# A change to a kernel

A Trainium2 kernel in raw Bass. Each change is traced through the code before it is run; then its result is given, and at the end why.

## The inputs

From the reference program:

~~~python
kernel_name = 'mk_gnn_resnorm_d4_gnn_r64_8df693'
~~~

The reference program's inputs, by name, type and shape:

~~~text
x: float32 [100000, 64]
src: int32 [25000]
dst: int32 [25000]
edge_attr_16: float32 [25000, 16]
edge_weight: float32 [25000]
L0_gnn_W1: float32 [64, 80]
L0_gnn_W2: float32 [64, 64]
L0_gnn_attn: float32 [128]
L0_gnn_bias: float32 [64]
L1_gnn_W_phys: float32 [64, 64]
L1_gnn_W_neur: float32 [64, 64]
L1_gnn_att_w: float32 [128]
L1_gnn_channel_fusion: float32 []
L1_gnn_mlp_w1: float32 [128, 64]
L1_gnn_mlp_b1: float32 [128]
L1_gnn_mlp_w2: float32 [64, 128]
L1_gnn_mlp_b2: float32 [64]
L1_gnn_ln1_g: float32 [64]
L1_gnn_ln1_b: float32 [64]
L1_gnn_ln2_g: float32 [64]
L1_gnn_ln2_b: float32 [64]
L2_gnn_W: float32 [64, 64]
L2_gnn_b: float32 [64]
~~~

## The kernel

This version passes the check below. Parts that the changes do not touch are left out, as marked.

~~~python
import concourse.bass as bass
from concourse import mybir
from contextlib import ExitStack
fp32 = mybir.dt.float32
i32 = mybir.dt.int32
ALU = mybir.AluOpType
ACT = mybir.ActivationFunctionType
AX = mybir.AxisListType
def gnn_resnorm_kernel(nc, x, src, dst, edge_attr, edge_weight, W1, W2, attn, bias0, W_phys, W_neur, att_w,
                       fusion, mlp_w1, mlp_b1, mlp_w2, mlp_b2, ln1_g, ln1_b, ln2_g, ln2_b, L2_W, L2_b, out):
    N, D = x.shape
    E, DE = edge_attr.shape
    HID = mlp_w1.shape[0]
    P = 125
    TC = E // P
    GC = 8
    NG = TC // GC
    Q = GC // 2
    EW = Q * P
    QB = TC // 2
    GE = GC * P
    NB = 1024
    NBLK = -(-N // NB)
    RW = 136
    NL = 3
# ... lines 26 to 34 left out
    GROUPS = range(NG)
    def dram(name, shape):
        return nc.dram_tensor(name, shape, fp32).ap()
# ... lines 38 to 45 left out
    with ctx:
# ... lines 47 to 49 left out
        def S(name):
            if name not in names:
                names[name] = ctx.enter_context(nc.semaphore(name))
            return names[name]
# ... lines 54 to 57 left out
        rdst, rsrc, rmisc = rr[:, :, 0:D], rr[:, :, D:2 * D], rr[:, :, 2 * D:RW]
# ... lines 59 to 64 left out
        msg = [wk[:, 2 * GE + 1024 * j:2 * GE + 1024 * j + 1024] for j in range(2)]
        rec = [wk[:, 2 * GE + 2048 + GC * RW * j:2 * GE + 2048 + GC * RW * (j + 1)] for j in range(2)]
        w_ = [wk[:, 512 * j:512 * j + 512] for j in range(12)]
        LANES = range(NL)
        b_x1, b_h, b_s = ([sb(f"{n}{l}", [128, 512]) for l in LANES] for n in ("b_x1", "b_h", "b_s"))
        b_gl = [sb(f"b_gl{l}", [128, 1024]) for l in LANES]
        e_a, e_b, e_c, e_d, q_a, q_b = (sb(n, [128, 512]) for n in ("e_a", "e_b", "e_c", "e_d", "q_a", "q_b"))
        ring = [e_b, e_c, e_d]
# ... lines 73 to 91 left out
        src_i, dst_i, dpos_i, rank_i, sfin_i = (sb(n, [128, TC], i32) for n in ("src_i", "dst_i", "dpos_i", "rank_i", "sfin_i"))
        spos_i, fidx_i, dps_i = src_i, dst_i, dpos_i
# ... lines 94 to 104 left out
        sdot, vsum, rs_c = (sb(n, [P, 2, GC]) for n in ("sdot", "vsum", "rs_c"))
        r5c = sb("r5c", [P, TC])
        r6c = r5c
# ... lines 108 to 123 left out
        e0, e1 = bank(6), bank(7)
        def col(v, n=128):
            return vec[0:n, v:v + 1]
        def bc(a, d):
            return a.unsqueeze(2).broadcast_to((a.shape[0], a.shape[1], d))
        def t3(a, c=GC):
            return a.rearrange("p (c d) -> p c d", c=c)
        def row8(r):
            return rowc[0:P, r, :].unsqueeze(1).broadcast_to((P, GC, D))
        def grp(a, g):
            return a[:, g * GC:g * GC + GC]
        def play(*programs):
            at = [(next(p), j) for j, p in enumerate(programs)]
            live = {j: t for t, j in at if t is not None}
            while live:
                j = min(live, key=lambda k: (live[k], k))
                t = next(programs[j], None)
                if t is None:
# ... lines 142 to 150 stand in the diff
                name, eng, us, *rest = part.split()
                mark = {c: [r[1:] for r in rest if r[0] == c] for c in "+-<"}
                prev = mark["<"][0].split(",") if mark["<"] else [steps[-1][0]] if steps else []
                steps.append((name, eng, float(us), mark["+"], mark["-"], [(key, p, 0.0) for p in prev] + list(deps.get(name, ()))))
# ... lines 155 to 172 stand in the diff
        for m in range(2):
            unit(("sm", m), 0, "add dve .5;t pe .8 +e0;copy dve .45 -e0;max dve .75;" + HOPS_ + ";wt pe 2 +e0 +e1;wc dve 1.6 -e0 -e1" +
                 (";wt2 pe 1.2 +e1;wc2 dve 1.4 -e1" if m else ""),
# ... lines 176 to 189 stand in the diff
            layer, g = n // NG, n % NG
            two = None if n < 2 else ("dst", n - NG - 2) if NG + 2 <= n < 2 * NG + 2 else ("main", n - 2)
            done = "a" if two and two[0] == "dst" else "sum"
            deps = {k: list(v) for k, v in deps.items()}
            if two:
                after = list(after) + [(two, done, 0)]
                deps.setdefault("same", []).append((two, done, EDGES_IN))
            if layer != 1:
                one = ("main", n - 1)
                if g:
# ... lines 200 to 263 stand in the diff
            in_turn("main", layer * NG, layer * NG + NG)
# ... lines 265 to 270 stand in the diff
        uses = {"e0": [], "e1": []}
        held = []
        on = {}
        def use(b, t):
            return sorted(uses[b]).index(t)
# ... lines 276 to 285 left out
        def make_plan():
            free = dict(START)
            spare = {"e0": START["pe"], "e1": START["pe"]}
            lane_free, x_free, last, lane_of = [START["pe"] for _ in LANES], [-1e9 for _ in LANES], [None for _ in LANES], {}
            end, at_, jobs = {}, {k: {} for k in order}, [[] for _ in LANES]
            on.update({k: {} for k in order})
            left, then, ready = {}, {}, {}
# ... lines 293 to 330 left out
            while any(opened.values()):
                best = None
                for eng, steps_ in opened.items():
# ... lines 334 to 337 left out
                    wait = max(GRACE, SAME_TABLE) if eng == "act" else GRACE
# ... lines 339 to 343 left out
                _, engs, us, takes, gives, _ = units[key]["steps"][name]
                on[key][name] = eng
                if "|" not in engs:
                    us = us * slow(eng, t) + switch(eng, name)
                if eng == "act":
                    table[0] = TABLES.get(name, table[0])
# ... lines 350 to 356 stand in the diff
                end[key, name] = done + .1
                for r in takes:
                    if r == "lane":
# ... lines 360 to 396 left out
        at, jobs = make_plan()
# ... lines 398 to 406 left out
        def ringed(n):
            return S(f"ringed{n % 3}"), 128 * (n // 3 + 1)
        steps = [0]
# ... lines 410 to 832 left out
            nc.vector.tensor_copy(grp(score, g), e0[0:P, 0:GC]).then_inc(S("e0_free"), 1)
# ... lines 834 to 912 left out
            nc.vector.tensor_reduce(vsum[:, 1, :], t3(q_a[0:P, :]), AX.X, ALU.add).then_inc(S("src_var"), 1)
# ... lines 914 to 943 left out
        def prep_dve(dve, t, k, vc):
            step = [0]
            def own(ins):
                step[0] = stepped(ins)
            def ready():
                dve.wait_ge(S("dve_step"), step[0])
# ... lines 950 to 970 left out
            nc.vector.tensor_copy(vc[0:P + 2, :], e0[0:P + 2, 0:TC]).then_inc(S("e0_free"), 1)
# ... lines 972 to 990 left out
            nc.vector.tensor_copy(rflags[:, 0:2, :].rearrange("d f c -> d (f c)"), e0[0:D, 0:2 * TC]).then_inc(S("e0_free"), 1)
# ... lines 992 to 1019 left out
        def softmax_pe(pe, t, m):
# ... lines 1021 to 1028 left out
            for j, (step, arrays) in enumerate((("wt", (m1, m2)),) if m == 0 else (("wt", (m1, m2)), ("wt2", (m1, m2)))):
# ... lines 1030 to 1032 left out
                if j == 0:
                    pe.wait_ge(S("e0_free"), use("e0", t[step]))
# ... lines 1035 to 1045 left out
        def softmax_dve(dve, t, m):
            step = [0]
            def own(ins):
                step[0] = stepped(ins)
                dve.wait_ge(S("dve_step"), step[0])
            def rowscan(k, flags, start, op0, op1):
# ... lines 1052 to 1059 left out
                dve.wait_ge(S("e1_free"), use("e1", t[f"hop{k % 4}a"]) + 1)
                dve.drain().then_inc(S("hop_rows"), 1)
# ... lines 1062 to 1067 stand in the diff
            settled(dve)
            nc.vector.tensor_tensor(score[:, :], score[:, :], r5c[:, :], ALU.add).then_inc(S("scored"), 1)
            yield t["copy"]
            dve.wait_ge(S("sm_scores_ps"), m + 1)
            nc.vector.tensor_copy(sc_b, e0[0:QB, 0:2 * P]).then_inc(S("e0_free"), 1)
            yield t["max"]
            dve.wait_ge(S("e0_free"), use("e0", t["t"]) + 1)
# ... lines 1075 to 1082 left out
            dve.wait_ge(S("e1_free"), use("e1", t["hop0b"]) + 1)
# ... lines 1084 to 1142 left out
            nc.vector.tensor_copy(alpha[:, 1, :], e0[0:P, 0:TC]).then_inc(S("e0_free"), 1)
# ... lines 1144 to 1262 left out
        def main2_dve(dve, n, t):
            g = n - 2 * NG
            yield t["msg"]
            message(dve, n, rdst, disd, g)
            yield t["same"]
            same_of(dve, n, vcs, g)
            a = rdst[0:P, GC * g:GC * g + GC, :]
            yield t["cen"]
            nc.vector.tensor_tensor(a, a, row8(R_C2), ALU.add).then_inc(S("dst_centred"), 1)
            yield t["var"]
            dve.wait_ge(S("dst_sq"), NG + g + 1)
            nc.vector.tensor_reduce(vsum[:, 0, :], t3(e_d[0:P, :]), AX.X, ALU.add).then_inc(S("dst_var"), 1)
            yield t["nrm"]
            dve.wait_ge(S("dst_rstd"), NG + g + 1)
            k = stepped(nc.vector.reciprocal(sdot[:, 0, :], rs_c[:, 0, :]))
            nc.vector.tensor_tensor(a, a, bc(rs_c[:, 0, :], D), ALU.mult).then_inc(S("x3_none"), 1)
            dve.wait_ge(S("dve_step"), k)
            nc.vector.tensor_tensor(grp(r6c, g), sdot[:, 0, :], grp(r6c, g), ALU.mult)
            yield t["out"]
            dve.wait_ge(S("agg_rows"), n - NG + 1)
            dve.wait_ge(*gathered(2, g))
            uu = t3((q_a, q_b)[g % 2][0:P, :])
            nc.vector.tensor_tensor(uu, t3(e1[0:P, :]), rsrc[0:P, GC * g:GC * g + GC, :], ALU.add).then_inc(S("e1_free"), 1)
            dve.wait_ge(S("e1_free"), use("e1", t["rows"]) + 1)
            nc.vector.tensor_tensor(uu, uu, row8(R_C2), ALU.add).then_inc(S("src_centred"), 1)
            yield t["v"]
            dve.wait_ge(S("src_sq"), NG + g + 1)
            nc.vector.tensor_reduce(vsum[:, 1, :], t3(ring[g % 2][0:P, :]), AX.X, ALU.add).then_inc(S("src_var"), 1)
            yield t["fin"]
            dve.wait_ge(S("src_rstd"), NG + g + 1)
            nc.vector.tensor_tensor(rsrc[0:P, GC * g:GC * g + GC, :], uu, bc(rs_c[:, 1, :], D), ALU.mult).then_inc(S("x3_src"), 1)
        def main2_act(act, n, t):
# ... lines 1295 to 1299 left out
            nc.scalar.activation(t3(e_d[0:P, :]), rdst[0:P, GC * g:GC * g + GC, :], ACT.Square).then_inc(S("dst_sq"), 1)
# ... lines 1301 to 1309 left out
            nc.scalar.activation(ring[g % 2][0:P, :], (q_a, q_b)[g % 2][0:P, :], ACT.Square).then_inc(S("src_sq"), 1)
            yield t["rs"]
            act.wait_ge(S("src_var"), NG + g + 1)
            nc.scalar.activation(rs_c[:, 1, :], vsum[:, 1, :], ACT.Abs_reciprocal_sqrt, bias=col(EPSV, P),
                                 scale=1.0 / D).then_inc(S("src_rstd"), 1)
        def main2_sp(sp, n, t):
            g = n - 2 * NG
# ... lines 1317 to 1329 stand in the diff
            yield t["msg"]
            message(dve, n, rdst, rmisc[0:P, :, 0], g)
            yield t["same"]
            same_of(dve, n, vcs, g)
            yield t["out"]
            dve.wait_ge(S("agg_rows"), n - NG + 1)
            uu = t3((q_a, q_b)[g % 2][0:P, :])
# ... lines 1337 to 1353 stand in the diff
                                 scale=1.0 / D).then_inc(S("src_rstd"), 1)
# ... lines 1355 to 1361 stand in the diff
            return a[o:o + 2 * FLAT].rearrange("(f p l) -> p f l", f=4, l=128)
        def f3(a):
# ... lines 1364 to 1367 left out
        def ix_hop_pe(pe, t, k, a):
            yield t
            pe.wait_ge(S("ix_swap"), k + 1)
            pe.wait_ge(S("e1_free"), use("e1", t))
# ... lines 1372 to 1383 left out
        def index_sp(sp):
# ... lines 1385 to 1387 left out
            sp.dma_start(sfl.bitcast(i32)[0:full, :], src[0:full * 256].rearrange("(p f) -> p f", f=256)).then_inc(S("ix_in"), 16)
            sp.dma_start(sfl.bitcast(i32)[full:full + 1, 0:E - full * 256], src[full * 256:E].rearrange("(o f) -> o f", o=1)).then_inc(
# ... lines 1390 to 1393 left out
            sp.dma_start(d[:, 0:128], dst[0:FLAT // 2].rearrange("(p f) -> p f", f=128)).then_inc(S("ix_in"), 16)
            sp.dma_start(d[0:rows_, 128:256], dst[FLAT // 2:FLAT // 2 + rows_ * 128].rearrange("(p f) -> p f", f=128)).then_inc(
                S("ix_in"), 16)
            sp.dma_start(d[rows_:rows_ + 1, 128:128 + over - rows_ * 128],
                         dst[FLAT // 2 + rows_ * 128:E].rearrange("(o f) -> o f", o=1)).then_inc(S("ix_in"), 16)
            sp.dma_start(sc_b.bitcast(i32).rearrange("q (h p) -> q h p", h=2), src.rearrange("(h q p) -> q h p", h=2, q=QB)).then_inc(
# ... lines 1400 to 1410 stand in the diff
            yield IX["join"] - 3
            sp.wait_ge(S("list_st"), 64)
            sp.dma_start(f3(w_[5][:, 256:512]), flat(slist, 1)).then_inc(S("ix_b"), 16)
# ... lines 1414 to 1420 stand in the diff
            yield IX["keys"] + 4
            sp.wait_ge(S("keys_st"), 48)
# ... lines 1423 to 1437 stand in the diff
            yield at["sm", 1]["add"] - 15
            sp.dma_start(br3(ew_b), edge_weight.rearrange("(h q p) -> q h p", h=2, q=QB)).then_inc(S("ew_in"), 16)
        def index_dve(dve):
            clk, step = [IX["sort1"]], [0]
# ... lines 1442 to 1450 left out
            def ready():
                dve.wait_ge(S("dve_step"), step[0])
# ... lines 1453 to 1461 left out
            def cp(o, a):
                ready()
                own(nc.vector.tensor_copy(o, a))
# ... lines 1465 to 1473 left out
            def sort(a, b, tmp, dt):
                yield tick(dt)
                ts(b, a, sgn[:, 0:1], None, ALU.mult)
                a, b = b, a
                for lg in range(1, 9):
                    for s in range(lg - 1, -1, -1):
                        yield from stage(a, b, 1 << s, dt, s == lg - 1)
                        a, b = b, a
                for m in range(7):
                    yield tick(dt)
                    ts(b, a, sgn[:, m + 1:m + 2], None, ALU.mult)
                    a, b = b, a
                    for bit in range(m, 4, -1):
                        d = 1 << bit
                        yield tick(2 * dt)
                        ready()
                        for q in range(0, 128, 2 * d):
                            nc.vector.tensor_copy(tmp[q:q + d, :], a[q + d:q + 2 * d, :])
                            ins = nc.vector.tensor_scalar(tmp[q + d:q + 2 * d, :], a[q:q + d, :], -1.0, None, ALU.mult)
                        own(ins)
                        yield tick(dt)
                        stt(b, a, sgn[:, 3 + bit:4 + bit], tmp, ALU.mult, ALU.min)
                        yield tick(dt)
                        ts(a, b, sgn[:, 3 + bit:4 + bit], None, ALU.mult)
                    yield tick(dt)
                    ready()
                    own(nc.vector.transpose(b, a))
                    a, b = b, a
                    for bit in range(min(m, 4), -1, -1):
                        yield from stage(a, b, 1 << bit, dt)
                        a, b = b, a
                    yield tick(dt)
                    ready()
                    own(nc.vector.transpose(b, a))
                    a, b = b, a
                    for s in range(7, -1, -1):
                        yield from stage(a, b, 1 << s, dt)
                        a, b = b, a
                return a
# ... lines 1513 to 1523 left out
            def undo_stage(a, b, j, m, done=None):
# ... lines 1525 to 1536 left out
                if done:
                    ready()
                    nc.vector.nop().then_inc(S(done), 1)
# ... lines 1540 to 1564 left out
            ts(gi, sf, float(HALF), None, ALU.is_ge)
# ... lines 1566 to 1572 stand in the diff
            yield tick(0.5)
            ts(ei, bits, FLAT - 1, None, ALU.bitwise_and)
            cp(w_[11][:, 256:512], ei)
# ... lines 1576 to 1586 left out
            ts(kf, kf, -1.0, HALF - 1.0, ALU.mult, ALU.add)
# ... lines 1588 to 1594 stand in the diff
            ts(a[:, 0:256], dfl.bitcast(i32), 2.0, None, ALU.mult)
# ... lines 1596 to 1600 left out
            for hop, h in ((0, "h1"), (1, "h2")):
                yield until(h)
                for j in (64, 32, 16, 8, 4, 2, 1):
                    first, last = j == 64, j == 1
                    if first:
# ... lines 1606 to 1608 left out
                        dve.wait_ge(S("e1_free"), use("e1", IX[h]) + 1)
                        a, b = b, a
                    yield from join_stage(a, b, j, level, "ix_swap" if last and hop == 0 else None)
                    a, b, level = b, a, level + 1
            yield until("keys")
# ... lines 1614 to 1620 stand in the diff
                    v = lambda y: f3(y)[:, f, ::-1] if back else f3(y)[:, f, :]
                    ins = nc.vector.tensor_tensor_scan(v(o), ones, v(data), start, ALU.mult, op)
                own(ins)
            def whole(k, o, back, op):
# ... lines 1625 to 1639 left out
                nc.vector.nop().then_inc(S("e1_free"), 1)
                nc.vector.nop().then_inc(S("hop_rows"), 1)
# ... lines 1642 to 1646 left out
                nc.vector.nop().then_inc(S("e1_free"), 1)
# ... lines 1648 to 1716 left out
            for hop, h in ((2, "h3"), (3, "h4")):
                for j in (1, 2, 4, 8, 16, 32, 64):
                    first, last = j == 1 and hop == 3, j == 64
                    if first:
# ... lines 1721 to 1724 left out
                        dve.wait_ge(S("e1_free"), use("e1", IX["h3"]) + 1)
# ... lines 1726 to 1732 left out
            dve.wait_ge(S("e1_free"), use("e1", IX["h4"]) + 1)
# ... lines 1734 to 1738 left out
            nc.vector.nop().then_inc(S("masks_free"), 1)
# ... lines 1740 to 1743 left out
            cp(w_[0], wi)
            yield tick(1.2)
# ... lines 1746 to 1752 stand in the diff
            yield tick(0.6)
            k2 = pair[0].bitcast(i32)
            ts(w_[3][:, 0:256].bitcast(i32), W[:, 256:512], FLAT - 1, None, ALU.bitwise_and)
            stt(k2[:, 0:256], ei, 15, w_[3][:, 0:256].bitcast(i32), ALU.logical_shift_left, ALU.bitwise_or)
            yield tick(0.6)
            yield from address(w_[3], X["io"], w_[9], w_[2], 256)
# ... lines 1759 to 1775 stand in the diff
                loads = ((m1, q_dpos), (m2, q_rank), (sc_b, q_spos), (q_a[0:QB, 0:2 * P], q_ddeg))
            else:
                loads = ((q_a[0:QB, 0:2 * P], q_dps), (q_a[0:QB, 2 * P:4 * P], q_sdeg))
# ... lines 1779 to 1785 left out
        def prep2_dve(dve, t, k):
            step = [0]
            def own(ins):
                step[0] = stepped(ins)
                dve.wait_ge(S("dve_step"), step[0])
            deg, rs, fin = (q_a[0:QB, 0:2 * P], q_b[0:QB, 0:2 * P], q_a[0:QB, 2 * P:4 * P]) if k == 0 else (None, None, q_b[0:QB, 0:2 * P])
            yield t["a"]
            dve.wait_ge(S("prep2_in"), (64, 96)[k])
            if k == 0:
                nc.vector.tensor_scalar(rs, deg, 1.0, None, ALU.max).then_inc(S("prep2_deg"), 1)
# ... lines 1796 to 1811 left out
                nc.vector.tensor_copy(rank_i[0:P, :], e0[0:P, TC:2 * TC]).then_inc(S("e0_free"), 1)
# ... lines 1813 to 1816 left out
                nc.vector.tensor_copy(diss[:, :], e0[0:P, TC:2 * TC]).then_inc(S("e0_free"), 1)
# ... lines 1818 to 1821 left out
            nc.vector.tensor_copy((fidx_f, sfin_i)[k][0:P, :], e0[0:P, 0:TC]).then_inc(S("e0_free"), 1)
            dve.drain().then_inc(S("prep2_done"), 1)
        def prep2_pe(pe, t, k):
            fin = (q_a[0:QB, 2 * P:4 * P], q_b[0:QB, 0:2 * P])[k]
# ... lines 1826 to 1856 left out
        MAIN = ([(g, at["main", g]) for g in GROUPS], [(n, at["main", n]) for n in range(2 * NG, 3 * NG)],
# ... lines 1858 to 1872 left out
        def setup_loads(act):
            act.wait_ge(S("cleared"), 1)
            n = 0
            def get(o, a):
                nonlocal n
                act.dma_start(o, a).then_inc(S("loaded"), 16)
                n += 16
# ... lines 1880 to 1950 left out
        def signs_dve(dve):
            step = [0]
            def own(ins):
                step[0] = stepped(ins)
                dve.wait_ge(S("dve_step"), step[0])
# ... lines 1956 to 1960 left out
            own(ins)
# ... lines 1962 to 1968 stand in the diff
            sp_programs += [lists_sp(sp, t0, k, (dlist, slist)[k]) for k, t0 in LISTS]
# ... lines 1970 to 1972 left out
            sp_programs += [carry_sp(sp, at["lay", layer], layer) for layer in range(4)]
            sp_programs += [edges_sp(sp, n, dlist if n < 2 * NG else slist, t0) for n, t0 in EDGES]
# ... lines 1975 to 1984 stand in the diff
            pool.wait_ge(S("pool_c"), 1)
# ... lines 1986 to 1991 left out
            def at(ap):
                return bass.IndirectOffsetOnAxis(ap=ap, axis=0)
            def gather(o, tab, ix, s, rows_n=None):
                kw = {} if rows_n is None else dict(bounds_check=rows_n - 1, oob_is_err=False)
                pool.indirect_dma_start(out=o, out_offset=None, in_=tab, in_offset=at(ix), **kw).then_inc(s, 16)
            def scatter(tab, rows_n, ix, a, s):
                pool.indirect_dma_start(out=tab, out_offset=at(ix), in_=a, in_offset=None, bounds_check=rows_n - 1,
                                        oob_is_err=False).then_inc(s, 16)
            pool.wait_ge(S("src_ready"), 1)
            pool.sem_inc(S("pool_turn"))
            for g in GROUPS:
                if g >= 2:
                    pool.wait_ge(*gathered(0, g - 2))
                    pool.sem_inc(S("pool_turn"))
# ... lines 2006 to 2008 left out
            pool.sem_inc(S("pool_turn"))
# ... lines 2010 to 2022 left out
            for g in GROUPS:
                if g >= 3:
                    pool.wait_ge(*ringed(g - 3))
                    pool.wait_ge(S("xs_sum"), g - 2)
                    pool.sem_inc(S("pool_turn"))
                for k in range(GC):
                    gather(ring[g % 3][:, D * k:D * k + D], x0tab, dpos_i[:, GC * g + k:GC * g + k + 1], ringed(g)[0])
            for g in GROUPS:
# ... lines 2031 to 2033 left out
                pool.sem_inc(S("pool_turn"))
# ... lines 2035 to 2037 left out
            for g in GROUPS:
                pool.wait_ge(S(f"r_in{g // 5}"), 160)
                pool.wait_ge(*gathered(2, g - 2))
                pool.sem_inc(S("pool_turn"))
# ... lines 2042 to 2046 left out
            for g in GROUPS:
                pool.wait_ge(*gathered(3, g - 2))
                pool.sem_inc(S("pool_turn"))
                for b in range(GC * g, GC * g + GC):
# ... lines 2051 to 2063 stand in the diff
            pe_programs += [prep_pe(pe, at["prep", k], k, (vcd, vcs)[k]) for k in range(2)]
            pe_programs += lanes(pe, dense_pe, src_pe, dst_pe)
# ... lines 2066 to 2084 left out
        def _(dve):
# ... lines 2086 to 2108 left out
            dve_programs = [srcix_dve(dve), signs_dve(dve), setup_dve(dve), index_dve(dve)]
# ... lines 2110 to 2113 left out
            dve_programs += [carry_dve(dve, at["lay", layer], layer) for layer in range(4)]
            dve_programs += [prep2_dve(dve, at["prep2", k], k) for k in range(2)]
# ... lines 2116 to 2123 stand in the diff
        'L1_gnn_mlp_w2', 'L1_gnn_mlp_b2', 'L1_gnn_ln1_g', 'L1_gnn_ln1_b', 'L1_gnn_ln2_g', 'L1_gnn_ln2_b', 'L2_gnn_W',
        'L2_gnn_b']
def kernel(**inputs):
# ... lines 2127 to 2132 left out
    for name in _INS:
# ... lines 2134 to 2137 left out
        args.append(nc.dram_tensor(f"in_{name}_dram", a.shape, _mybir.dt.from_np(a.dtype), kind="ExternalInput").ap())
    shape = inputs["x"].shape
    args.append(nc.dram_tensor("out_0_dram", shape, _mybir.dt.float32, kind="ExternalOutput").ap())
# ... lines 2141 to 2143 left out
~~~

## The check

Each version is built for the chip and then run in the instruction-level simulator with its race detector on. The run must end, and the outputs must be finite and agree with the reference within bounds. A version can fail by a data race, a semaphore race, a deadlock, NaN or inf, wrong values, a read of memory that it has not written, or a refusal by the build. The simulator fills memory that was never written with NaN and refuses most reads of bytes that still belong to an earlier tile.

## Change 1, to the kernel above

~~~diff
--- before.py
+++ after.py
@@ -142,9 +142,11 @@
                     del live[j]
                 else:
                     live[j] = t
-        IX = dict(sort1=62, join=247, h1=254, h2=270, keys=286, cb=300, la=314, fb=328, nb=342, eb=356, derive=370, undo=402,
-                  h3=418, h4=436, out=446, pack=453, sort2=462, end=690)
+        IX = dict(sort1=62, join=232, h1=239, h2=254, keys=269, cb=281, la=293, fb=305, nb=317, eb=329, derive=341, undo=368,
+                  h3=384, h4=402, out=410, pack=416, sort2=424, end=602)
         units, order = {}, []
+        STAGED = 3
+        FINAL = [("only", g) for g in GROUPS] + [("src", g) for g in GROUPS]
         def unit(key, rank, text, after=(), **deps):
             steps = []
             for part in text.split(";"):
@@ -155,18 +157,20 @@
             steps[0][5].extend(after)
             units[key] = dict(rank=rank, steps={s_[0]: s_ for s_ in steps})
             order.append(key)
-        MLP = ("w1 pe 1.3;gelu act 1.1;w2 pe 2.1;sq3 act .7;j3 pe 1.2;r3 act .7;mt dve .75;d pe 1.2;v dve .75;sq4 act .65;"
-               "j4 pe 1.2;r4 act .7{};x2 dve .7;")
+        MLP = ("w1 pe 1.15;gelu act 1.1;w2 pe 2.1;sq3 act .7;j3 pe 1.13;r3 act .7;mt dve .75;d pe 1.13;v dve .75;sq4 act .63;"
+               "j4 pe 1.13;r4 act .7{};x2 dve .7;")
         LAST_MLP = MLP.format(" -lane")
         MLP = MLP.format("")
         LANDED, STORED, EDGES_IN = 1.8, 4.5, 5.0
+        unit(("packed", 0), 0, f"t sp {IX['sort2'] + 8}")
+        unit(("ordered", 0), 0, f"t sp {IX['end'] - IX['sort2']}", [(("packed", 0), "t", 0)])
         for g in GROUPS:
-            unit(("u1", g), 0, "t pool 12.2", [(("u1", g - 1), "t", 0)] if g else ())
-            unit(("u2", g), 0, "t pool 12.2", [(("u2", g - 1) if g else ("u1", NG - 1), "t", 0)])
+            unit(("u1", g), 0, "t pool 10.5", [(("u1", g - 1), "t", 0)] if g else ())
+            unit(("u2", g), 0, "t pool 10.7", [(("u2", g - 1) if g else ("u1", NG - 1), "t", 0)])
             p = [(("l0", g - 1), k, 0) for k in ("f", "fl", "s")] if g else [None] * 3
-            unit(("l0", g), 2, "xt pe .5 +e0;xc act .6 -e0;et pe .4 +e0;ec act .35 -e0;f pe 2.2 +e1;fc act .6 -e1;fl dve .75;"
-                 "s pe 1 +e0;out dve .2 -e0", [(("u1", g), "t", LANDED)], **(dict(xc=p[:1], fc=p[1:2], fl=p[2:]) if g else {}))
-            unit(("l0d", g), 2, "a dve .75;b dve 1.45", [(("u2", g), "t", LANDED)] + ([(("l0d", g - 1), "b", 0)] if g else []))
+            unit(("l0", g), 2, "xt pe .68 +e0;xc act .6 -e0;et pe .4 +e0;ec act .3 -e0;f pe 2.05 +e1;fc act .6 -e1;fl dve .7;"
+                 "s pe 1.1 +e0;out dve .2 -e0", [(("u1", g), "t", LANDED)], **(dict(xc=p[:1], fc=p[1:2], fl=p[2:]) if g else {}))
+            unit(("l0d", g), 2, "a dve .7;b dve 1.41", [(("u2", g), "t", LANDED)] + ([(("l0d", g - 1), "b", 0)] if g else []))
         HOPS_ = ";".join("hop{0} dve {1};hop{0}a pe .7 +e1;hop{0}s dve .8 -e1;hop{0}b pe .4 +e1;hop{0}c dve {2} -e1".format(k, h, c)
                          if k != 2 else "exp act .5;sum dve .75;hop2 dve .2;hop2a pe .7 +e1;hop2s dve .8 -e1;hop2b pe .4 +e1;hop2c dve 2.4 -e1"
                          for k, h, c in ((0, .2, 2.2), (1, .2, 1.9), (2, .2, 2.4), (3, .2, 4.8)))
@@ -176,14 +180,14 @@
                  [(("l0", g), "out", 0) for g in GROUPS] + [(("l0d", g), "b", 0) for g in GROUPS] if m == 0 else
                  [(("src", g), "h", 0) for g in GROUPS] + [(("xd1", g), "dot", 0) for g in GROUPS])
         def ends_unit(layer, after, **deps):
-            us = .3 * GC if layer == 1 else .27 * GC
+            us = .23 * GC
             both = " +e1" if layer == 1 else ""
             unit(("lay", layer), 0, ";".join(f"b{g} pe {us}" + (" +e0" + both if g == 0 else "") for g in GROUPS) +
                  ";scan dve {} -e0{};t pe 1 +e1;copy dve .5 -e1".format(4.5 if layer == 1 else 2.3, both.replace("+", "-")), after, **deps)
         ends_unit(0, [(("sm", 0), "wc", 0)])
         CARRIED = 3.5
         MAIN_A = "msg dve .7;same dve 1.2;"
-        MAIN_B = "sum pe 1.8 +e0;copy act .6 -e0;rows pe 1.1 +e1;"
+        MAIN_B = "sum pe 1.4 +e0;copy act .6 -e0;rows pe 1.2 +e1;"
         PREP2 = "a dve 1.8;rs act .5;b dve .5;p pe 2.4 +e0 +e1;c dve 1.6 -e0 -e1;q pe .5 +e0;d dve .4 -e0"
         def sums_unit(n, text, after, **deps):
             before_ = {0: ("main", n - 2), 1: ("dst", n - NG - 2), 2: ("main", n - 2), 3: ("main", n - 2)}
@@ -200,64 +204,69 @@
                     deps.setdefault("copy", []).append((one, "rows", 0))
             unit(("dst", g) if layer == 1 else ("main", n), 1, text, after, **deps)
         for g in GROUPS:
-            sums_unit(g, MAIN_A + MAIN_B + "out dve .75 -e1;add dve .75", [(("lay", 0), "copy", CARRIED if g == 0 else 0)],
+            sums_unit(g, MAIN_A + MAIN_B + "out dve .75 -e1;add dve .75", [(("lay", 0), "copy", CARRIED if g == 0 else 0), (("packed", 0), "t", 0)],
                       **(dict(out=[(("main", g - 2), "out", STORED)]) if g >= 2 else {}))
-        unit(("prep2", 0), 1, PREP2, [(("lay", 0), "copy", 4.0)], a=[])
+        unit(("prep2", 0), 1, PREP2, [(("lay", 0), "copy", 4.0), (("ordered", 0), "t", 4.0)], a=[])
         for g in GROUPS:
             unit(("xd1", g), 2, "a dve 1.4;sq act .65;var dve .7;rs act .3;mul dve .7;dot dve 1.45",
                  [(("main", NG - 1 if g == 0 else g), "add", 0), (("prep2", 0), "d", 0)] + ([(("xd1", g - 1), "dot", 0)] if g else []))
-            unit(("u3", g), 0, "t pool 12.2", [(("u3", g - 1), "t", 0)] + ([(("x1s", g - 3), "add", 0)] if g >= 3 else []) if g else
+            unit(("u3", g), 0, "t pool 10.5", [(("u3", g - 1), "t", 0)] + ([(("x1s", g - 3), "add", 0)] if g >= 3 else []) if g else
                  [(("u2", NG - 1), "t", 0), (("prep2", 0), "d", 1)] + [(("main", n), "out", STORED) for n in (NG - 2, NG - 1)])
             unit(("x1s", g), 1, "add dve .7;cen dve 1.4;sq act .65;var dve .7;rs act .3;mul dve .7",
                  [(("u3", g), "t", LANDED)] + ([(("x1s", g - 1), "mul", 0)] if g else []))
-            unit(("src", g), 1, "t pe .5 +lane;x act 1.2;s pe 2.2;r act .7;h dve .9;" + LAST_MLP + "rows pe .5;out act|dve .7",
+            unit(("src", g), 1, "t pe .68 +lane;x act 1.06;s pe 2.05;r act .7;h dve .81;" + LAST_MLP + "rows pe .68;out act|dve .65",
                  [(("x1s", g), "mul", 0)])
         ends_unit(1, [(("sm", 1), "wc2", 0)])
         LISTED = "a dve 1.3;b dve .9;pa pe .7 +e0;h dve .9;pc dve .5 -e0;c dve .1;pb pe 2 +e0 +e1;f dve 1 -e0 -e1"
         unit(("prep", 1), 1, LISTED, [(("lay", 1), "scan", 4.5)])
         unit(("prep2", 1), 1, PREP2, [(("prep", 1), "f", 3.0)])
         for g in GROUPS:
-            sums_unit(NG + g, "msg dve 1.4;same dve 1.2;t pe .5 +lane;x act .6;a pe 2.2;ag act 1;o pe 1.2;g act .6;c pe 2.3;sq act .7;"
-                      "j pe 1.2;r act .7;h dve .75;" + LAST_MLP + "rows pe .5;out dve 1.3",
+            sums_unit(NG + g, "msg dve 1.3;same dve 1.2;t pe .68 +lane;x act .6;a pe 2.05;ag act 1;o pe 1.06;g act .6;c pe 2;sq act .6;"
+                      "j pe 1.13;r act .7;h dve .75;" + LAST_MLP + "rows pe .68;out dve 1.4",
                       [(("lay", 1), "copy", CARRIED if g == 0 else 0)] + [(("xd1", g), "mul", 0)],
                       **(dict(out=[(("u4", g - 2), "t", STORED)]) if g >= 2 else {}))
-            unit(("u4", g), 0, "t pool 12", [(("u4", g - 1) if g else ("u3", NG - 1), "t", 0), (("dst", g), "out", 0)])
+            unit(("u4", g), 0, "t pool 10.5", [(("u4", g - 1) if g else ("u3", NG - 1), "t", 0), (("dst", g), "out", 0)])
             unit(("rl", g), 0, "t sp 1.8", [(("rl", g - 1), "t", 0)] if g else [(("u4", NG - 1), "t", 2.5), (("prep2", 1), "d", 0)])
-            unit(("u5", g), 0, "t pool 12.6", [(("u5", g - 1), "t", 0) if g else (("u4", NG - 1), "t", STORED)] +
+            unit(("u5", g), 0, "t pool 11.2", [(("u5", g - 1), "t", 0) if g else (("u4", NG - 1), "t", STORED)] +
                  [(("rl", g // 5 * 5 + 4), "t", 3.5)])
         unit(("l2w", 0), 0, "t dve 2.2", [(("rl", NG - 1), "t", 3.5), (("prep2", 1), "d", 0)])
         ends_unit(2, [(("l2w", 0), "t", 0)])
         unit(("l3w", 0), 0, "t dve .8", [(("lay", 2), "scan", 0)])
         for g in GROUPS:
             n = 2 * NG + g
-            sums_unit(n, MAIN_A + "cen dve .75;sum pe 1.8 +e0 <same;sqd act .65 <cen;copy act .6 -e0 <sum;rows pe 1.1 +e1;var dve .7 <sqd;"
+            sums_unit(n, MAIN_A + "cen dve .75;sum pe 1.6 +e0 <same;sqd act .63 <cen;copy act .6 -e0 <sum;rows pe 1.5 +e1;var dve .7 <sqd;"
                       "rst act .6;nrm dve 1.4;out dve 1.4 -e1 <rows,nrm;sq act .65;v dve .7;rs act .3;fin dve .75",
                       [(("lay", 2), "copy", CARRIED if g == 0 else 0)], out=[(("u5", g), "t", LANDED)],
                       **({k: [(("main", n - 1), p, 0)] for k, p in (("sqd", "var"), ("rst", "nrm"), ("sq", "v"), ("rs", "fin"))} if g else {}))
-            unit(("u6", g), 0, "t pool 12.6", [(("u6", g - 1), "t", 0)] if g else
+            unit(("u6", g), 0, "t pool 10.8", [(("u6", g - 1), "t", 0)] if g else
                  [(("u5", NG - 1), "t", 0)] + [(("main", 3 * NG - 1), "fin", STORED)])
-            unit(("only", g), 1, "t dve .75", [(("u6", g), "t", LANDED)] + ([(("u7", g - 3), "t", 2.5)] if g >= 3 else []) +
-                 ([(("only", g - 1), "t", 0)] if g else []))
-            unit(("u7", g), 0, "t pool 12", [(("u7", g - 1), "t", 0) if g else (("u6", NG - 1), "t", 0), (("only", g), "t", 0)] +
-                 ([(("dense", NBLK - 1 - k), "out", STORED) for k in range(3)] if g == 0 else []))
+            if g < STAGED:
+                unit(("only", g), 1, "t dve .75", [(("u6", g), "t", LANDED)] + ([(("only", g - 1), "t", 0)] if g else []))
         ends_unit(3, [(("u6", 0), "t", LANDED), (("l3w", 0), "t", 0)], **{f"b{g}": [(("u6", g), "t", LANDED)] for g in GROUPS if g})
         for g in GROUPS:
             n = 3 * NG + g
-            ring_free = [(("u7", NG - 3 + g) if g < 3 else ("u8", g - 3), "t", 2.5)]
-            sums_unit(n, MAIN_A + MAIN_B + "out dve .75 -e1;sq act .65;v dve .7;rs act .3;fin dve .75",
-                      [(("lay", 3), "copy", CARRIED if g == 0 else 0), (("only", NG - 1), "t", 0)] +
-                      ([(("main", n - 2), "fin", 0)] if g >= 2 else []), sq=ring_free,
-                      **({k: [(("main", n - 1), p, 0)] for k, p in (("rs", "fin"),)} if g else {}))
-            unit(("u8", g), 0, "t pool 12", [(("u8", g - 1) if g else ("u7", NG - 1), "t", 0), (("main", n), "fin", 0)])
+            sums_unit(n, MAIN_A + MAIN_B + "out dve .75 -e1;sq act .65;v dve .7;rs act .3;fin dve .75" +
+                      (";own dve .75 <msg" if g >= STAGED else ""),
+                      [(("lay", 3), "copy", CARRIED if g == 0 else 0)] + ([(("main", n - 2), "fin", 0)] if g >= 2 else []),
+                      **({"rs": [(("main", n - 1), "fin", 0)], "sq": [(("main", n - 1), "v", 0)], "v": [(("main", n - 1), "rs", 0)]} if g else {}))
+        for p, (kind, g) in enumerate(FINAL):
+            step = ("only", g), "t", 0
+            if kind == "src":
+                step = ("main", 3 * NG + g), "fin", 0
+            elif g >= STAGED:
+                step = ("main", 3 * NG + g), "own", 0
+            unit(("final", p), 0, "t pool 10.6", [(("final", p - 1) if p else ("u6", NG - 1), "t", 0), step] +
+                 ([(("dense", NBLK - 1 - k), "out", STORED) for k in range(NL)] if p == 0 else []))
         for n in range(NBLK):
-            unit(("dense", n), 2, "t pe .5 +lane;u act|dve .75;c pe 1.2;sq act .6;j pe 1.2;r act 1.3;h dve 1.45;" + MLP +
-                 "sq5 act .75;j5 pe 1.2;r5 act .7 -lane;o dve .75;rows pe .5;out act|dve .7", [(("dense", n - 1), "t", 0)] if n else ())
+            unit(("dense", n), 2, "t pe .68 +lane;u act|dve .7;c pe 1.13;sq act .6;j pe 1.13;r act 1.27;h dve 1.35;" + MLP +
+                 "sq5 act .72;j5 pe 1.13;r5 act .7 -lane;o dve .75;rows pe .68;out act|dve .65", [(("dense", n - 1), "t", 0)] if n else ())
         def in_turn(kind, first, last, only=None):
             for n in range(first + 1, last):
                 steps, prev = units[kind, n]["steps"], units[kind, n - 1]["steps"]
                 for name in only or steps:
-                    steps[name][5].append(((kind, n - 1), name, 0))
-        for kind in ("l0", "l0d", "xd1", "x1s", "only"):
+                    if name in prev:
+                        steps[name][5].append(((kind, n - 1), name, 0))
+        for kind in ("l0", "l0d", "xd1", "x1s"):
             in_turn(kind, 0, NG)
         in_turn("dst", 0, NG, ("msg", "same", "a", "out"))
         for layer in (0, 2, 3):
@@ -265,6 +274,7 @@
         BUSY = ((IX["sort1"], IX["join"], 2.4), (IX["join"], IX["sort2"], 1.8), (IX["sort2"], IX["end"], 2.2))
         TABLES = {"gelu": 1, "g": 1, "exp": 2, "r": 3, "r3": 3, "r4": 3, "r5": 3, "rs": 3, "rst": 3}
         START = dict(pe=44.0, act=44.0, dve=44.0, pool=16.0, sp=0.0)
+        OVERLAP = dict(pe=.27, act=.1, dve=.08)
         GRACE, X_IN, SAME_TABLE = .1, 6.0, 0.0
         HOLD = ((("u3", 0, "t"), ("src", 0, "t")), (("lay", 1, "b10"), ("dst", 2, "t")))
         HOLD = [((a[0:2], a[2]), (z[0:2], z[2])) for a, z in HOLD]
@@ -350,7 +360,7 @@
                 for e in engs.split("|"):
                     opened[e].remove((key, name))
                 done = t + us
-                free[eng] = done
+                free[eng] = t + max(us - OVERLAP.get(eng, 0.0), .6 * us)
                 while t in at_[key].values():
                     t += 1e-6
                 at_[key][name] = t
@@ -1062,6 +1072,7 @@
             yield t["add"]
             dve.wait_ge(S("src_scores" if m else "l0_s"), NG)
             if m == 0:
+                dve.wait_ge(S("e0_free"), use("e0", at["l0", NG - 1]["s"]) + 1)
                 dve.wait_ge(S("prep_ps"), 2)
                 nc.vector.tensor_scalar(prow[:, 0, :], rflags[0:1, CW, :], 1.0, -NEG, ALU.subtract, ALU.mult)
                 nc.vector.tensor_scalar(prow[:, 1, :], rflags[0:1, CWN, :], 1.0, -NEG, ALU.subtract, ALU.mult)
@@ -1317,13 +1328,18 @@
             yield t["fin"] + 1
             sp.wait_ge(S("x3_src"), g + 1)
             in_two(sp, table3(x3tab, g), rsrc[0:P, GC * g:GC * g + GC, :], S("x3_st"))
+        def staged(g):
+            return (e_b[:, :], e_c[:, :], rec[1][:, 512:1024])[g]
         def only_dve(dve, t, g):
             yield t["t"]
             dve.wait_ge(*gathered(3, g))
             dve.wait_ge(S("x3_none"), g + 1)
-            dve.wait_ge(*ringed(NG + g - 3))
-            nc.vector.tensor_tensor(t3(ring[(NG + g) % 3][0:P, :]), rdst[0:P, GC * g:GC * g + GC, :], bc(grp(r6c, g), D),
-                                    ALU.mult).then_inc(S("final_rows"), 1)
+            nc.vector.tensor_tensor(t3(staged(g)[0:P, :]), rdst[0:P, GC * g:GC * g + GC, :], bc(grp(r6c, g), D),
+                                    ALU.mult).then_inc(S("only_rows"), 1)
+        def own_dve(dve, t, g):
+            a = rdst[0:P, GC * g:GC * g + GC, :]
+            yield t["own"]
+            nc.vector.tensor_tensor(a, a, bc(grp(r6c, g), D), ALU.mult).then_inc(S("only_rows"), 1)
         def main3_dve(dve, n, t):
             g = n - 3 * NG
             slot = NG + g
@@ -1337,17 +1353,18 @@
             nc.vector.tensor_tensor(uu, t3(e1[0:P, :]), rsrc[0:P, GC * g:GC * g + GC, :], ALU.add).then_inc(S("e1_free"), 1)
             yield t["v"]
             dve.wait_ge(S("src_sq"), NG + slot + 1)
-            nc.vector.tensor_reduce(vsum[:, 1, :], t3(ring[(NG + slot) % 3][0:P, :]), AX.X, ALU.add).then_inc(S("src_var"), 1)
+            dve.wait_ge(S("src_rstd"), NG + slot)
+            nc.vector.tensor_reduce(vsum[:, 1, :], t3(e_d[0:P, :]), AX.X, ALU.add).then_inc(S("src_var"), 1)
             yield t["fin"]
             dve.wait_ge(S("src_rstd"), NG + slot + 1)
-            nc.vector.tensor_tensor(t3(ring[(NG + slot) % 3][0:P, :]), uu, bc(rs_c[:, 1, :], D), ALU.mult).then_inc(S("final_rows"), 1)
+            nc.vector.tensor_tensor(rsrc[0:P, GC * g:GC * g + GC, :], uu, bc(rs_c[:, 1, :], D), ALU.mult).then_inc(S("src_rows"), 1)
         def main3_act(act, n, t):
             g = n - 3 * NG
             slot = NG + g
             yield t["sq"]
             act.wait_ge(S("e1_free"), use("e1", t["rows"]) + 1)
-            act.wait_ge(*ringed(NG + slot - 3))
-            nc.scalar.activation(ring[(NG + slot) % 3][0:P, :], (q_a, q_b)[g % 2][0:P, :], ACT.Square).then_inc(S("src_sq"), 1)
+            act.wait_ge(S("src_var"), NG + slot)
+            nc.scalar.activation(e_d[0:P, :], (q_a, q_b)[g % 2][0:P, :], ACT.Square).then_inc(S("src_sq"), 1)
             yield t["rs"]
             act.wait_ge(S("src_var"), NG + slot + 1)
             nc.scalar.activation(rs_c[:, 1, :], vsum[:, 1, :], ACT.Abs_reciprocal_sqrt, bias=col(EPSV, P),
@@ -1355,7 +1372,7 @@
         ix_tile = {n: w_[j] for j, n in enumerate(("isb", "kp", "kn", "cb", "ka", "la", "fb", "nb", "eb", "t", "io", "es"))}
         sfl, dfl, eio = w_[0][:, 0:256], w_[1][:, 0:256], w_[9][:, 0:256].bitcast(i32)
         srt = [w_[2][:, 0:256], w_[2][:, 256:512], w_[3][:, 0:256]]
-        pair = [w_[5], w_[6], w_[7]]
+        pair = [w_[11], w_[9], w_[10]]
         def flat(a, o=0):
             return a[o:o + FLAT].rearrange("(f p l) -> p f l", f=2, l=128)
         def flat4(a, o=0):
@@ -1400,11 +1417,11 @@
                 S("src_in"), 16)
             sp.dma_start(br3(q_b[0:QB, 0:2 * P]), edge_weight.rearrange("(h q p) -> q h p", h=2, q=QB)).then_inc(S("src_in"), 16)
             yield 2
-            sp.wait_ge(S("dlist_made"), 1)
+            sp.wait_ge(S("lists_made"), 1)
             sp.dma_start(flat(dlist, 1), f3(w_[4][:, 0:256])).then_inc(S("list_st"), 16)
             sp.dma_start(dlist[0:1].rearrange("(o f) -> o f", o=1), neg2[:, 0:1]).then_inc(S("list_st"), 16)
             yield IX["join"] - 6
-            sp.wait_ge(S("slist_made"), 1)
+            sp.wait_ge(S("lists_made"), 2)
             sp.dma_start(slist[1:1 + FLAT].rearrange("(p f) -> p f", f=256), w_[0][:, 0:256]).then_inc(S("list_st"), 16)
             sp.dma_start(slist[0:1].rearrange("(o f) -> o f", o=1), neg2[:, 0:1]).then_inc(S("list_st"), 16)
             sp.dma_start(elist.rearrange("(p f) -> p f", f=256), w_[11][:, 256:512]).then_inc(S("elist_st"), 16)
@@ -1414,7 +1431,7 @@
             sp.wait_ge(S("elist_st"), 16)
             sp.dma_start(f3(w_[11][:, 0:256]), flat(elist)).then_inc(S("ix_b"), 16)
             yield IX["keys"] + 1
-            sp.wait_ge(S("keys_made"), 1)
+            sp.wait_ge(S("index_made"), 1)
             sp.dma_start(flat4(klist, 1), f3(ix_tile["ka"])).then_inc(S("keys_st"), 16)
             for o in (0, 2 * FLAT + 1):
                 sp.dma_start(klist[o:o + 1].rearrange("(o f) -> o f", o=1), neg2[:, 1:2]).then_inc(S("keys_st"), 16)
@@ -1423,15 +1440,19 @@
             sp.dma_start(f3(ix_tile["kp"]), flat4(klist, 0)).then_inc(S("keys_in"), 16)
             sp.dma_start(f3(ix_tile["kn"]), flat4(klist, 2)).then_inc(S("keys_in"), 16)
             yield IX["out"] + 5
-            sp.wait_ge(S("unpacked"), 1)
+            sp.wait_ge(S("index_made"), 2)
             for j, t in enumerate((q_spos, q_dps)):
                 sp.dma_start(flat(t), f3(w_[0][:, 256 * j:256 * j + 256])).then_inc(S("q_st"), 16)
             for j, t in enumerate((q_ddeg, q_sdeg)):
                 sp.dma_start(flat(t), f3(w_[1][:, 256 * j:256 * j + 256])).then_inc(S("q_st"), 16)
+            yield IX["sort2"] + 4
+            sp.wait_ge(S("index_made"), 3)
+            sp.wait_ge(S("q_st"), 64)
+            sp.sem_inc(S("index_out"), 1)
             yield IX["end"] + 1
-            sp.wait_ge(S("ordered"), 1)
+            sp.wait_ge(S("index_made"), 4)
             for j, t in enumerate((q_dpos, q_rank)):
-                sp.dma_start(t.rearrange("(p f) -> p f", f=256), w_[4][:, 256 * j:256 * j + 256]).then_inc(S("q_st"), 16)
+                sp.dma_start(t.rearrange("(p f) -> p f", f=256), w_[10][:, 256 * j:256 * j + 256]).then_inc(S("q_st"), 16)
             yield IX["end"] + 3
             sp.wait_ge(S("q_st"), 96)
             sp.sem_inc(S("index_out"), 1)
@@ -1566,7 +1587,7 @@
             yield tick(1)
             stt(key, ki, 15, eio, ALU.logical_shift_left, ALU.bitwise_or)
             stt(key, gi, 31, key, ALU.logical_shift_left, ALU.bitwise_or)
-            s1 = yield from sort(srt[0], srt[1], srt[2], 1.05)
+            s1 = yield from sort(srt[0], srt[1], srt[2], 0.95)
             bits = s1.bitcast(i32)
             ei, ki, gi = (w_[j][:, 0:256].bitcast(i32) for j in (5, 6, 7))
             kf, gf = w_[8][:, 0:256], w_[8][:, 256:512]
@@ -1588,7 +1609,7 @@
             yield tick(1)
             tt(w_[0][:, 0:256], gf, kf, ALU.add)
             ready()
-            nc.vector.nop().then_inc(S("slist_made"), 1)
+            nc.vector.nop().then_inc(S("lists_made"), 1)
             a, b = JOIN
             yield until("join")
             dve.wait_ge(S("ix_b"), 32)
@@ -1614,7 +1635,7 @@
             X = ix_tile
             assert a is X["ka"]
             ready()
-            nc.vector.nop().then_inc(S("keys_made"), 1)
+            nc.vector.nop().then_inc(S("index_made"), 1)
             def scan(o, data, back, op, start=0.0):
                 ready()
                 for f in range(4):
@@ -1746,7 +1767,7 @@
             ts(w_[7].bitcast(i32), W, 15, FLAT - 1, ALU.logical_shift_right, ALU.bitwise_and)
             cp(w_[1], w_[7].bitcast(i32))
             ready()
-            nc.vector.nop().then_inc(S("unpacked"), 1)
+            nc.vector.nop().then_inc(S("index_made"), 1)
             yield until("pack")
             ei = w_[8][:, 0:256].bitcast(i32)
             ts(ei, X["es"][:, 0:256], float(KEY2), None, ALU.add)
@@ -1759,17 +1780,19 @@
             cp(w_[2][:, 0:256].bitcast(i32), w_[3][:, 0:256])
             yield tick(0.6)
             stt(k2[:, 256:512], ei, 15, w_[2][:, 0:256].bitcast(i32), ALU.logical_shift_left, ALU.bitwise_or)
+            ready()
+            nc.vector.nop().then_inc(S("index_made"), 1)
             yield until("sort2")
-            s2 = yield from sort(pair[0], pair[1], pair[2], 1.31)
+            s2 = yield from sort(pair[0], pair[1], pair[2], 1.0)
             yield tick(0.6)
             ts(w_[8].bitcast(i32), s2.bitcast(i32), FLAT - 1, None, ALU.bitwise_and)
-            cp(w_[4], w_[8].bitcast(i32))
+            cp(w_[10], w_[8].bitcast(i32))
             ready()
             yield until("end")
-            nc.vector.nop().then_inc(S("ordered"), 1)
+            nc.vector.nop().then_inc(S("index_made"), 1)
         def prep2_sp(sp, t, k):
             yield t["a"] - 3
-            sp.wait_ge(S("index_out"), 1)
+            sp.wait_ge(S("index_out"), 2)
             sp.wait_ge(S("carry_fb"), k + 1)
             if k == 0:
                 sp.wait_ge(S("sm_weights_ps"), 1)
@@ -1962,7 +1985,7 @@
             own(nc.vector.tensor_scalar(sgn[:, 0:10], bio[:, 0:10], -2.0, 1.0, ALU.mult, ALU.add))
             yield 6
             dve.wait_ge(S("ix_in"), 80)
-            nc.vector.tensor_copy(w_[4][:, 0:256], dfl.bitcast(i32)).then_inc(S("dlist_made"), 1)
+            nc.vector.tensor_copy(w_[4][:, 0:256], dfl.bitcast(i32)).then_inc(S("lists_made"), 1)
         @block.sync
         def _(sp):
             sp_programs = [index_sp(sp), setup_sp(sp)]
@@ -1975,10 +1998,9 @@
             sp_programs += [main0_sp(sp, n, t0) for n, t0 in MAIN[0]] + [main2_sp(sp, n, t0) for n, t0 in MAIN[1]]
             sp_programs += [rload_sp(sp, at["rl", g], g) for g in GROUPS]
             play(*sp_programs)
-            for k in range(3):
-                sp.wait_ge(*ringed(3 * NG - 1 - k))
             for l in LANES:
                 sp.wait_ge(S(f"rows_st{l}"), 16 * before(l, len(lane_jobs[l]), dense=1, src=1))
+            sp.wait_ge(S("final_st"), 256 * NG)
         @block.gpsimd
         def _(pool):
             nc.gpsimd.memset(ident[:, :], 1.0).then_inc(S("pool_c"), 1)
@@ -2051,13 +2073,16 @@
                     gather(rdst[:, b, :], x3tab, spos_i[:, b:b + 1], gathered(3, g)[0], E)
             for l in LANES:
                 pool.wait_ge(S(f"rows_st{l}"), 16 * before(l, len(lane_jobs[l]), dense=1, src=1))
-            for n in range(2 * NG):
-                pool.wait_ge(S("final_rows"), n + 1)
+            for kind, g in FINAL:
+                pool.wait_ge(S("only_rows" if kind == "only" else "src_rows"), g + 1)
                 pool.sem_inc(S("pool_turn"))
-                ix = (fidx_i, sfin_i)[n // NG]
                 for k in range(GC):
-                    b = GC * (n % NG) + k
-                    scatter(out, N, ix[:, b:b + 1], ring[(NG + n) % 3][:, D * k:D * k + D], ringed(NG + n)[0])
+                    b = GC * g + k
+                    if kind == "src":
+                        rows, ix = rsrc[:, b, :], sfin_i
+                    else:
+                        rows, ix = rdst[:, b, :] if g >= STAGED else staged(g)[:, D * k:D * k + D], fidx_i
+                    scatter(out, N, ix[:, b:b + 1], rows, S("final_st"))
         @block.tensor
         def _(pe):
             pe_programs = [srcix_pe(pe), setup_pe(pe), index_pe(pe)]
@@ -2116,8 +2141,9 @@
             dve_programs += [main0_dve(dve, n, t0) for n, t0 in MAIN[0]]
             dve_programs += [xd1_dve(dve, at["xd1", g], g) for g in GROUPS] + [x1s_dve(dve, at["x1s", g], g) for g in GROUPS]
             dve_programs += [l2w_dve(dve, at["l2w", 0]), l3w_dve(dve, at["l3w", 0])]
-            dve_programs += [main2_dve(dve, n, t0) for n, t0 in MAIN[1]] + [only_dve(dve, at["only", g], g) for g in GROUPS]
+            dve_programs += [main2_dve(dve, n, t0) for n, t0 in MAIN[1]] + [only_dve(dve, at["only", g], g) for g in range(STAGED)]
             dve_programs += [main3_dve(dve, n, t0) for n, t0 in MAIN[2]]
+            dve_programs += [own_dve(dve, t0, n - 3 * NG) for n, t0 in MAIN[2] if n - 3 * NG >= STAGED]
             play(*dve_programs)
 _INS = ['x', 'src', 'dst', 'edge_attr_16', 'edge_weight', 'L0_gnn_W1', 'L0_gnn_W2', 'L0_gnn_attn', 'L0_gnn_bias',
         'L1_gnn_W_phys', 'L1_gnn_W_neur', 'L1_gnn_att_w', 'L1_gnn_channel_fusion', 'L1_gnn_mlp_w1', 'L1_gnn_mlp_b1',
~~~

### Trace

1. Hunks in diff order.
- Timetable `IX` shortened; `STAGED = 3` and `FINAL` are new.
- Planner costs change. New units `("packed",0)` and `("ordered",0)`; main 0 now waits for packed, prep2 0 for ordered. `u7`/`u8` become `final`.
- `in_turn` skips names that the previous unit lacks. `OVERLAP` frees an engine earlier in the plan.
- `softmax_dve` gains an `e0_free` wait.
- `only_dve` writes `staged(g)`; `own_dve` is new. main3 squares into `e_d` and finishes in `rsrc`.
- `pair` moves from w_5, w_6, w_7 to w_11, w_9, w_10. Semaphores merge into `lists_made` and `index_made`; `index_out` now counts to 2.
- Sort 2's result goes to w_10. The scatters read `rdst`, `rsrc` or staged tiles and count on `final_st`.

2. Sizes. The `r_in{g // 5}` indexing and the step `g // 5 * 5 + 4` require NG to be a multiple of 5. `final_st`: 2·NG groups × 8 scatters × 16 = 256·NG, equal to the final wait. It is waited on only at its total, so no partial count is misread.

3. Do the merged counters mix increments? `lists_made`: value 1 comes from the `tensor_copy` in `signs_dve`, around time 6. Value 2 comes from a nop after `ready()`, after the whole first sort. VectorE is strict FIFO, and `dve_step` awaits the completion of instructions issued long after the copy. SP waits for 1, then 2. The order is fixed.

4. `index_made`: the four nops stand in DVE program order at keys, unpacked, packed and ordered, each behind `ready()`. SP waits 1, 2, 3, 4 in its own order. Before the last nop, `ready()` precedes `until("end")`, so the last own instruction (the copy into w_10) has completed. SP increments `index_out` both times itself, the first after `q_st` 64 and the second after 96. The dpos/rank DMAs are issued only after the first 64 have landed, so DMA counts cannot borrow from one another. This closes.

5. Does the new time window hold the sort? Counting ticks with one per stage gives 1+36+7+12+14+25+56 = 151. At 1.0 that fits 602−424 = 178. For sort 1, 151·0.95 = 143 against 232−62 = 170. The old ratios were 228/1.31 = 174 and 185/1.05 = 176; the new are 178 and 179. No less room than before. `until` is left out.

6. Does the new `pair` overwrite live data? `k2` is w_11, which is also `X["es"]`. `ts(ei, X["es"][:, 0:256], ...)` reads it first into w_8, and both stt writes use `ei` from w_8. `address(w_[3], X["io"], w_[9], w_[2], 256)` uses w_10 and w_9 before the sort takes them. Only w_11 is written before `address`, and it is not among its arguments. The sort then uses w_11, w_9 and w_10. Its result `s2` is one of the two ping-pong tiles, never tmp, so the copy into w_10 is free. The definition of `W` is left out, but its printed read in `ts(w_[3]...)` precedes the first write of `k2`.

7. Sort 2 can now run beside main 0. Columns in wk: with GE = 1000, the area before msg is 0:2000, msg is 2000:4048, and rec is 4048:5136 and 5136:6224. w_8 starts at 4096; w_9 to w_11 take 4608:6144. The old pair (2560:4096) would meet msg; the new one does not. w_8 is clear of msg as well. rec overlaps w_8 to w_11, so does main 0 write rec? Its body is left out. prep2 0 awaits `index_out` 2, so work behind prep2 is ordered after the sort and the w_10 DMAs. The area 0:2000 holds w_0 and w_1, whose stores are awaited by `q_st` 64, and w_2/w_3, whose reads finish before `index_made` 3. The wait inside `edges_sp` is left out.

8. `softmax_dve` waits for the release by l0's last `out`. `uses` holds the take time of `s`, and that `out` precedes `add` in the plan through unit sm's dependencies. The producing copy is earlier in DVE order and earlier releases depend on nothing later, so no cycle forms.

9. Staged tiles. only 0, 1, 2 write e_b, e_c and `rec[1][:, 512:1024]`; 512 columns fit in 1088, and `t3` gives 8×64. Are old readers gone? `gathered(3, g)` follows the x3 stores, which follow main2 `fin`, and so the `v` reads of e_b/e_c. rec's layer-1 scatters precede the r loads. Nothing printed in main3 writes these tiles again, so the missing ring wait has nothing to guard.

10. `own_dve`, g = 3, a middle g, and NG−1: it multiplies `rdst` in place after `msg` of the same n, which reads it earlier on DVE. PE may read `rdst` in lay 3 `b{g}`; that PE work precedes the rows behind `agg_rows`. Main 3 enters after main 1's `fin`, whose `out` waited on `agg_rows`, so DVE is already ordered after PE. `only_rows` is incremented by 0, 1, 2 and then own 3 onward in turn; own 3 is held behind all of lay 3, far after only 2 is ready.

11. main3 with slot = NG+g. For g = 0, Square waits `src_var` ≥ 2NG, main2's last `v`; the last `var` read of e_d is earlier on DVE. For g = 1 it waits 2NG+1, the `v` of g = 0. `v` waits `src_sq` 2NG+g+1, then `src_rstd` 2NG+g, which protects `vsum` from the previous `rs`. Square → v → Square closes.

12. Can `rs` n overwrite `rs_c` before `fin` n−1 reads it? `rs` waits only for `v` n. If DVE placed `v` n ahead of `fin` n−1, this would be a race. The plan makes `v` n depend on `rs` n−1, the same step that frees `fin` n−1, so `fin` is ready no later than `v`. The tie rule is left out. `v` n also needs `out` n and Square n, which usually come later. Possible, not shown.

13. `fin` writes `rsrc` group g after `out` on the same engine has read it; the path through e1, Square, `v` and `rs` confirms completion. The scatter waits `src_rows` g+1. `rsrc[:, b, :]` and `rdst[:, b, :]` have the shape that the gather already uses. Rows beyond P in rec and rr depend on unseen initialisation.

14. Does pool stall? It takes all the only/own groups, then src. main3 no longer waits on ring scatters, so no pool progress is needed. SP waits for the row stores, then `final_st`. No cycle.

15. Weighing. No printed line gives a certain failure. The riskiest new access is sort 2 in w_9 to w_11 during main 0, closed against msg by the offsets 4608 > 4048 and against later users by `sp.wait_ge(S("index_out"), 2)`. Next come the `rs_c` order of step 12 and the pad rows of step 13. The forecast is a pass, with a data race as the main alternative.

Verdict before the run: it passes the check (chance of passing: 70 in 100).

### Result

The version passed the check.

## Why change 1 passed

A near version failed with a data race:

~~~text
RaceCondition: Single-core race (core 0)
WRITE(vsum) without proper synchronization with prior op READ(vsum) which is Activation instruction #1968, but this WRITE is only synchronized with Activation instructions through #1966.
Prior Instruction I-18841 : ACT Activation wait:S[src_var]>=57 out=[dt.float32@rs_c_set+8:[[16, 125], [1, 8]]] in=[dt.float32@vsum_set+8:[[16, 125], [1, 8]], dt.float32@vec_set+9:[[20, 125], [1, 1]], 0.015625, 0] func=ActivationFunctionType.Abs_reciprocal_sqrt  update:S[src_rstd]++1
[cut]
~~~

From that version to this one:

~~~diff
--- before.py
+++ after.py
@@ -249,5 +249,5 @@
                       (";own dve .75 <msg" if g >= STAGED else ""),
                       [(("lay", 3), "copy", CARRIED if g == 0 else 0)] + ([(("main", n - 2), "fin", 0)] if g >= 2 else []),
-                      **({"rs": [(("main", n - 1), "fin", 0)], "sq": [(("main", n - 1), "v", 0)]} if g else {}))
+                      **({"rs": [(("main", n - 1), "fin", 0)], "sq": [(("main", n - 1), "v", 0)], "v": [(("main", n - 1), "rs", 0)]} if g else {}))
         for p, (kind, g) in enumerate(FINAL):
             step = ("only", g), "t", 0
@@ -1354,4 +1354,5 @@
             yield t["v"]
             dve.wait_ge(S("src_sq"), NG + slot + 1)
+            dve.wait_ge(S("src_rstd"), NG + slot)
             nc.vector.tensor_reduce(vsum[:, 1, :], t3(e_d[0:P, :]), AX.X, ALU.add).then_inc(S("src_var"), 1)
             yield t["fin"]
~~~

The tightest spot is `vsum[:, 1, :]`, one tile reused in every trip. `rs` of trip n-1 reads it on ScalarE; `v` of trip n rewrites it on VectorE. In the near version `v` waited only on `src_sq`. The Square of trip n waits for `e1_free` (its own trip's `out`) and for `S("src_var"), NG + slot`, that is, for the previous `v`; neither needs the previous `rs`, so ScalarE may carry it before that `rs`. Its `src_sq` then says nothing about that `rs`.

The message shows this: the reader waits `S[src_var]>=57`, is Activation #1968, and the write to `vsum` was ordered only through #1966. That #1966 is the next Square is likely; the message does not name it.

This version adds `dve.wait_ge(S("src_rstd"), NG + slot)`. The increment sits on the `rs` instruction, and the count NG + slot = 2NG + g is reached only when the previous `rs` has completed. The plan edge `"v": [(("main", n - 1), "rs", 0)]` places `v` after that `rs` in planned time, so the new wait fits the queue order. What the wait would do without the edge is not run. The deciding rule is the message's: a write must be synchronised with the earlier read. That attached updates fire on completion is a skill rule.

On a chip. No chip run of this version is shown, and a pass in the simulator leaves that open.

The trace in hindsight. Step 11 decided it: it names `src_rstd` at 2NG+g as what "protects `vsum` from the previous `rs`", which is exactly what the near run shows. One slip in step 7: "The area 0:2000 holds w_0 and w_1 ... and w_2/w_3" is inexact, since w_3 spans 1536:2048 and crosses 2000. The other counts recompute, 151 ticks and 256·NG among them. Step 15 ranks sort 2 in w_9 to w_11 as riskiest; the run points to `vsum`. The pass settles, for the simulator, the open order of `fin` and `rs` in step 12 and the pad rows of step 13. Steps 5, 7, 9, 12 and 13 leaned on left-out lines.

To carry over. When a change removes waits or reorders a planned pipeline around a single-buffered tile, check that the next write waits on a count that shows the last reader complete, for example its own or that of a later compute instruction on its engine, since a semaphore from another instruction on the reader's engine may be issued before that reader.
